# Final stage `gates_and_output`: building the per-strip gate diagonals is split between the vector and scalar engines, and the scalar engine's program is reordered to run strip by strip

A Trainium2 kernel in raw Bass, reviewed for correctness before it was run.

## The reference

~~~python
import numpy as np
import jax
import jax.numpy as jnp
def _softmax(x, axis=-1):
    return jax.nn.softmax(x, axis=axis)
def _gelu(x):
    return jax.nn.gelu(x, approximate=True)
def _silu(x):
    return jax.nn.silu(x)
def _sigmoid(x):
    return jax.nn.sigmoid(x)
def _layernorm(x, axis=-1, eps=1e-05):
    m = jnp.mean(x, axis=axis, keepdims=True)
    v = jnp.var(x, axis=axis, keepdims=True)
    return (x - m) / jnp.sqrt(v + eps)
def _scatter_add(tgt, idx, src, axis=0):
    return tgt.at[idx].add(src)
def _segment_sum(src, seg, n):
    return jax.ops.segment_sum(src, seg, n)
kernel_name = 'mk_metaformer_d2_conv_nchw256_r2_ea43e9'
def setup_inputs(seed: int=0):
    np.random.seed(seed)
    _w = jnp.asarray
    def _rec_inputs():
        import jax
        import jax.numpy as jnp
        _gk = jax.random.key(seed)
        x = -0.000125 + 0.9999 * jax.random.normal(jax.random.fold_in(_gk, 1), (8, 128, 64, 64), jnp.float32)
        return x
    x = _rec_inputs()
    def _L0_conv_setup():
        import jax, jax.numpy as jnp
        import numpy as np
        C = 128
        K = 7
        GC = 32
        G = C // GC
        RED = 4
        EPS = 1e-05
        key = jax.random.key(seed)
        ks = jax.random.split(key, 8)
        B, H, W = (8, 64, 64)
        Cr = C // RED
        x = jax.random.normal(ks[0], (B, C, H, W), jnp.float32)
        w1 = jax.random.normal(ks[1], (Cr, C), jnp.float32) * 0.05
        b1 = jax.random.normal(ks[2], (Cr,), jnp.float32) * 0.01
        bn_gamma = jnp.ones((Cr,), jnp.float32)
        bn_beta = jnp.zeros((Cr,), jnp.float32)
        bn_mean = jax.random.normal(ks[3], (Cr,), jnp.float32) * 0.1
        bn_var = jax.random.uniform(ks[4], (Cr,), jnp.float32, 0.5, 1.5)
        w2 = jax.random.normal(ks[5], (G * K * K, Cr), jnp.float32) * 0.05
        b2 = jax.random.normal(ks[6], (G * K * K,), jnp.float32) * 0.01
        return {'x': x, 'w1': w1, 'b1': b1, 'bn_gamma': bn_gamma, 'bn_beta': bn_beta, 'bn_mean': bn_mean, 'bn_var': bn_var, 'w2': w2, 'b2': b2}
    _L0_conv_all = _L0_conv_setup()
    _L0_conv_in = {k: v for k, v in _L0_conv_all.items() if k in ('w1', 'b1', 'bn_gamma', 'bn_beta', 'bn_mean', 'bn_var', 'w2', 'b2')}
    del _L0_conv_all
    def _L0_ffn_setup():
        import math
        import jax, jax.numpy as jnp
        import numpy as np
        CAPACITY_FACTOR = 1.25
        key = jax.random.key(seed)
        ks = jax.random.split(key, 5)
        B, L, D, F, E = (8, 4096, 128, 512, 8)
        h = jax.random.normal(ks[0], (B, L, D), dtype=jnp.float32)
        gate_w = jax.random.normal(ks[1], (D, E), dtype=jnp.float32) * 0.02
        gate_b = jnp.zeros((E,), dtype=jnp.float32)
        w1 = jax.random.normal(ks[2], (E, D, F), dtype=jnp.float32) * (1.0 / math.sqrt(D))
        b1 = jnp.zeros((E, F), dtype=jnp.float32)
        w2 = jax.random.normal(ks[3], (E, F, D), dtype=jnp.float32) * (1.0 / math.sqrt(F))
        b2 = jnp.zeros((E, D), dtype=jnp.float32)
        return {'h': h, 'gate_w': gate_w, 'gate_b': gate_b, 'w1': w1, 'b1': b1, 'w2': w2, 'b2': b2}
    _L0_ffn_all = _L0_ffn_setup()
    _L0_ffn_in = {k: v for k, v in _L0_ffn_all.items() if k in ('gate_w', 'gate_b', 'w1', 'b1', 'w2', 'b2')}
    del _L0_ffn_all
    def _L1_conv_setup():
        import jax, jax.numpy as jnp
        import numpy as np
        N, CIN, COUT, H, W = (32, 128, 128, 56, 56)
        key = jax.random.key(seed)
        k1, k2, k3 = jax.random.split(key, 3)
        x = jax.random.normal(k1, (N, CIN, H, W), dtype=jnp.float32)
        weight = jax.random.normal(k2, (COUT, CIN, 3, 3), dtype=jnp.float32) * 0.05
        bias = jax.random.normal(k3, (COUT,), dtype=jnp.float32)
        return {'x': x, 'weight': weight, 'bias': bias}
    _L1_conv_all = _L1_conv_setup()
    _L1_conv_in = {k: v for k, v in _L1_conv_all.items() if k in ('weight', 'bias')}
    del _L1_conv_all
    def _L1_ffn_setup():
        import jax, jax.numpy as jnp
        import numpy as np
        B, N, D = (16, 2048, 128)
        NUM_EXPERTS, TOP_K, HEADS = (4, 2, 4)
        N_EDGES = 524288
        LN_EPS = 1e-05
        def _layernorm(x, g, b):
            mu = x.mean(-1, keepdims=True)
            var = ((x - mu) ** 2).mean(-1, keepdims=True)
            return (x - mu) * jax.lax.rsqrt(var + LN_EPS) * g + b
        def _forward(x, edge_index, W_gat, att_src, att_dst, b_gat, ln_gamma, ln_beta, W1, b1, W2, b2):
            Bc, Nc, Dc = x.shape
            M = Bc * Nc
            x_flat = x.reshape(M, Dc)
            h = (x_flat @ W_gat).reshape(M, HEADS, NUM_EXPERTS)
            loops = jnp.arange(M, dtype=edge_index.dtype)
            src = jnp.concatenate([edge_index[0], loops])
            dst = jnp.concatenate([edge_index[1], loops])
            a_src = (h * att_src).sum(-1)
            a_dst = (h * att_dst).sum(-1)
            e = jax.nn.leaky_relu(a_src[src] + a_dst[dst], negative_slope=0.2)
            e_max = jax.ops.segment_max(e, dst, num_segments=M)
            ee = jnp.exp(e - e_max[dst])
            denom = jax.ops.segment_sum(ee, dst, num_segments=M)
            alpha = ee / (denom[dst] + 1e-16)
            msg = h[src] * alpha[:, :, None]
            agg = jax.ops.segment_sum(msg, dst, num_segments=M).reshape(M, HEADS * NUM_EXPERTS) + b_gat
            scores = _layernorm(agg, ln_gamma, ln_beta).reshape(M, HEADS, NUM_EXPERTS).mean(1)
            scores = scores.reshape(Bc, Nc, NUM_EXPERTS)
            topk_s, topk_i = jax.lax.top_k(scores, TOP_K)
            w = jax.nn.softmax(topk_s, axis=-1)
            out = jnp.zeros_like(x)
            for ei in range(NUM_EXPERTS):
                g = jnp.where(topk_i == ei, w, 0.0).sum(-1)
                hh = jax.nn.gelu(x @ W1[ei] + b1[ei], approximate=False)
                out = out + g[..., None] * (hh @ W2[ei] + b2[ei])
            return out
        key = jax.random.key(seed)
        ks = jax.random.split(key, 8)
        s = 0.05
        return {'x': jax.random.normal(ks[0], (B, N, D), jnp.float32), 'W_gat': jax.random.normal(ks[1], (D, HEADS * NUM_EXPERTS), jnp.float32) * s, 'att_src': jax.random.normal(ks[2], (HEADS, NUM_EXPERTS), jnp.float32) * s, 'att_dst': jax.random.normal(ks[3], (HEADS, NUM_EXPERTS), jnp.float32) * s, 'b_gat': jnp.zeros((HEADS * NUM_EXPERTS,), jnp.float32), 'ln_gamma': jnp.ones((HEADS * NUM_EXPERTS,), jnp.float32), 'ln_beta': jnp.zeros((HEADS * NUM_EXPERTS,), jnp.float32), 'W1': jax.random.normal(ks[4], (NUM_EXPERTS, D, 2 * D), jnp.float32) * s, 'b1': jnp.zeros((NUM_EXPERTS, 2 * D), jnp.float32), 'W2': jax.random.normal(ks[5], (NUM_EXPERTS, 2 * D, D), jnp.float32) * s, 'b2': jnp.zeros((NUM_EXPERTS, D), jnp.float32), 'edge_index': jax.random.randint(ks[6], (2, N_EDGES), 0, B * N, jnp.int32)}
    _L1_ffn_all = _L1_ffn_setup()
    _L1_ffn_in = {k: v for k, v in _L1_ffn_all.items() if k in ('W_gat', 'att_src', 'att_dst', 'b_gat', 'ln_gamma', 'ln_beta', 'W1', 'b1', 'W2', 'b2', 'edge_index')}
    del _L1_ffn_all
    return {'x': x, 'L0_conv_w1': _L0_conv_in['w1'], 'L0_conv_b1': _L0_conv_in['b1'], 'L0_conv_bn_gamma': _L0_conv_in['bn_gamma'], 'L0_conv_bn_beta': _L0_conv_in['bn_beta'], 'L0_conv_bn_mean': _L0_conv_in['bn_mean'], 'L0_conv_bn_var': _L0_conv_in['bn_var'], 'L0_conv_w2': _L0_conv_in['w2'], 'L0_conv_b2': _L0_conv_in['b2'], 'L0_ffn_gate_w': _L0_ffn_in['gate_w'], 'L0_ffn_gate_b': _L0_ffn_in['gate_b'], 'L0_ffn_w1': _L0_ffn_in['w1'], 'L0_ffn_b1': _L0_ffn_in['b1'], 'L0_ffn_w2': _L0_ffn_in['w2'], 'L0_ffn_b2': _L0_ffn_in['b2'], 'L1_conv_weight': _L1_conv_in['weight'], 'L1_conv_bias': _L1_conv_in['bias'], 'L1_ffn_W_gat': _L1_ffn_in['W_gat'], 'L1_ffn_att_src': _L1_ffn_in['att_src'], 'L1_ffn_att_dst': _L1_ffn_in['att_dst'], 'L1_ffn_b_gat': _L1_ffn_in['b_gat'], 'L1_ffn_ln_gamma': _L1_ffn_in['ln_gamma'], 'L1_ffn_ln_beta': _L1_ffn_in['ln_beta'], 'L1_ffn_W1': _L1_ffn_in['W1'], 'L1_ffn_b1': _L1_ffn_in['b1'], 'L1_ffn_W2': _L1_ffn_in['W2'], 'L1_ffn_b2': _L1_ffn_in['b2'], 'L1_ffn_edge_index': _L1_ffn_in['edge_index']}
def reference(x, L0_conv_w1, L0_conv_b1, L0_conv_bn_gamma, L0_conv_bn_beta, L0_conv_bn_mean, L0_conv_bn_var, L0_conv_w2, L0_conv_b2, L0_ffn_gate_w, L0_ffn_gate_b, L0_ffn_w1, L0_ffn_b1, L0_ffn_w2, L0_ffn_b2, L1_conv_weight, L1_conv_bias, L1_ffn_W_gat, L1_ffn_att_src, L1_ffn_att_dst, L1_ffn_b_gat, L1_ffn_ln_gamma, L1_ffn_ln_beta, L1_ffn_W1, L1_ffn_b1, L1_ffn_W2, L1_ffn_b2, L1_ffn_edge_index):
    import jax
    import jax.numpy as jnp
    def _L0_conv_ref(x, w1, b1, bn_gamma, bn_beta, bn_mean, bn_var, w2, b2):
        import jax, jax.numpy as jnp
        import numpy as np
        C = 128
        K = 7
        GC = 32
        G = C // GC
        RED = 4
        EPS = 1e-05
        B, Cc, H, W = x.shape
        t = jnp.einsum('bchw,oc->bohw', x, w1) + b1[None, :, None, None]
        scale = (bn_gamma / jnp.sqrt(bn_var + EPS))[None, :, None, None]
        t = (t - bn_mean[None, :, None, None]) * scale + bn_beta[None, :, None, None]
        t = jax.nn.relu(t)
        wt = jnp.einsum('bchw,oc->bohw', t, w2) + b2[None, :, None, None]
        wt = wt.reshape(B, G, K * K, H, W)
        pad = (K - 1) // 2
        xp = jnp.pad(x, ((0, 0), (0, 0), (pad, pad), (pad, pad)))
        xg = xp.reshape(B, G, GC, H + 2 * pad, W + 2 * pad)
        s = jnp.zeros((B, G, GC, H, W), x.dtype)
        for i in range(K):
            for j in range(K):
                s = s + wt[:, :, i * K + j][:, :, None] * xg[:, :, :, i:i + H, j:j + W]
        out = s * wt.sum(axis=2)[:, :, None]
        return out.reshape(B, Cc, H, W)
    def _L0_ffn_ref(h, gate_w, gate_b, w1, b1, w2, b2):
        import math
        import jax, jax.numpy as jnp
        import numpy as np
        CAPACITY_FACTOR = 1.25
        B, L, D = h.shape
        E = gate_w.shape[1]
        T = B * L
        C = max(1, math.ceil(CAPACITY_FACTOR * T / E))
        x = h.reshape(T, D)
        logits = x @ gate_w + gate_b
        probs = jax.nn.softmax(logits, axis=-1)
        idx = jnp.argmax(probs, axis=-1)
        prb = jnp.take_along_axis(probs, idx[:, None], axis=1)[:, 0]
        one_hot = jax.nn.one_hot(idx, E, dtype=jnp.float32)
        pos = (jnp.cumsum(one_hot, axis=0) * one_hot).sum(-1).astype(jnp.int32) - 1
        kept = pos < C
        pos_safe = jnp.where(kept, pos, C)
        buf = jnp.zeros((E, C, D), dtype=h.dtype).at[idx, pos_safe].set(x, mode='drop')
        hmid = jax.nn.relu(jnp.einsum('ecd,edf->ecf', buf, w1) + b1[:, None, :])
        ybuf = jnp.einsum('ecf,efd->ecd', hmid, w2) + b2[:, None, :]
        pos_g = jnp.minimum(pos, C - 1)
        y_tok = ybuf[idx, pos_g] * (prb * kept)[:, None]
        y = y_tok.reshape(B, L, D)
        y = jnp.nan_to_num(y, nan=0.0, posinf=10000.0, neginf=-10000.0)
        return y
    def _L1_conv_ref(x, weight, bias):
        import jax, jax.numpy as jnp
        import numpy as np
        N, CIN, COUT, H, W = (32, 128, 128, 56, 56)
        y = jax.lax.conv_general_dilated(x, weight, window_strides=(1, 1), padding=((1, 1), (1, 1)), dimension_numbers=('NCHW', 'OIHW', 'NCHW'))
        return jax.nn.relu(y + bias[None, :, None, None])
    def _L1_ffn_ref(x, W_gat, att_src, att_dst, b_gat, ln_gamma, ln_beta, W1, b1, W2, b2, edge_index):
        import jax, jax.numpy as jnp
        import numpy as np
        B, N, D = (16, 2048, 128)
        NUM_EXPERTS, TOP_K, HEADS = (4, 2, 4)
        N_EDGES = 524288
        LN_EPS = 1e-05
        def _layernorm(x, g, b):
            mu = x.mean(-1, keepdims=True)
            var = ((x - mu) ** 2).mean(-1, keepdims=True)
            return (x - mu) * jax.lax.rsqrt(var + LN_EPS) * g + b
        def _forward(x, edge_index, W_gat, att_src, att_dst, b_gat, ln_gamma, ln_beta, W1, b1, W2, b2):
            Bc, Nc, Dc = x.shape
            M = Bc * Nc
            x_flat = x.reshape(M, Dc)
            h = (x_flat @ W_gat).reshape(M, HEADS, NUM_EXPERTS)
            loops = jnp.arange(M, dtype=edge_index.dtype)
            src = jnp.concatenate([edge_index[0], loops])
            dst = jnp.concatenate([edge_index[1], loops])
            a_src = (h * att_src).sum(-1)
            a_dst = (h * att_dst).sum(-1)
            e = jax.nn.leaky_relu(a_src[src] + a_dst[dst], negative_slope=0.2)
            e_max = jax.ops.segment_max(e, dst, num_segments=M)
            ee = jnp.exp(e - e_max[dst])
            denom = jax.ops.segment_sum(ee, dst, num_segments=M)
            alpha = ee / (denom[dst] + 1e-16)
            msg = h[src] * alpha[:, :, None]
            agg = jax.ops.segment_sum(msg, dst, num_segments=M).reshape(M, HEADS * NUM_EXPERTS) + b_gat
            scores = _layernorm(agg, ln_gamma, ln_beta).reshape(M, HEADS, NUM_EXPERTS).mean(1)
            scores = scores.reshape(Bc, Nc, NUM_EXPERTS)
            topk_s, topk_i = jax.lax.top_k(scores, TOP_K)
            w = jax.nn.softmax(topk_s, axis=-1)
            out = jnp.zeros_like(x)
            for ei in range(NUM_EXPERTS):
                g = jnp.where(topk_i == ei, w, 0.0).sum(-1)
                hh = jax.nn.gelu(x @ W1[ei] + b1[ei], approximate=False)
                out = out + g[..., None] * (hh @ W2[ei] + b2[ei])
            return out
        return _forward(x, edge_index, W_gat, att_src, att_dst, b_gat, ln_gamma, ln_beta, W1, b1, W2, b2)
    def _gn(v, G=32, eps=1e-05):
        B_, C_, H_, W_ = v.shape
        g = v.reshape(B_, G, C_ // G, H_, W_)
        m = jnp.mean(g, axis=(2, 3, 4), keepdims=True)
        s = jnp.var(g, axis=(2, 3, 4), keepdims=True)
        return ((g - m) / jnp.sqrt(s + eps)).reshape(v.shape)
    def _ln_c(v, eps=1e-06):
        m = jnp.mean(v, axis=1, keepdims=True)
        s = jnp.var(v, axis=1, keepdims=True)
        return (v - m) / jnp.sqrt(s + eps)
    def _ln_t(v, eps=1e-05):
        m = jnp.mean(v, axis=-1, keepdims=True)
        s = jnp.var(v, axis=-1, keepdims=True)
        return (v - m) / jnp.sqrt(s + eps)
    def _to_tokens(v):
        B_, C_, H_, W_ = v.shape
        return v.reshape(B_, C_, H_ * W_).transpose(0, 2, 1)
    def _from_tokens(t, like):
        B_, C_, H_, W_ = like.shape
        return t.transpose(0, 2, 1).reshape(B_, C_, H_, W_)
    x = x + _L0_conv_ref(_ln_c(x), L0_conv_w1, L0_conv_b1, L0_conv_bn_gamma, L0_conv_bn_beta, L0_conv_bn_mean, L0_conv_bn_var, L0_conv_w2, L0_conv_b2)
    t = _to_tokens(x)
    t = t + _L0_ffn_ref(_ln_t(t), L0_ffn_gate_w, L0_ffn_gate_b, L0_ffn_w1, L0_ffn_b1, L0_ffn_w2, L0_ffn_b2)
    x = _from_tokens(t, x)
    x = x + _L1_conv_ref(_ln_c(x), L1_conv_weight, L1_conv_bias)
    t = _to_tokens(x)
    t = t + _L1_ffn_ref(_ln_t(t), L1_ffn_W_gat, L1_ffn_att_src, L1_ffn_att_dst, L1_ffn_b_gat, L1_ffn_ln_gamma, L1_ffn_ln_beta, L1_ffn_W1, L1_ffn_b1, L1_ffn_W2, L1_ffn_b2, L1_ffn_edge_index)
    x = _from_tokens(t, x)
    return x
_drawn_inputs = setup_inputs
def setup_inputs(seed=0):
    import zlib
    import numpy as np
    out = dict(_drawn_inputs(seed))
    spreads = {'L0_conv_bn_gamma': (1.0, 0.2),
     'L0_conv_bn_beta': (0.0, 0.1),
     'L0_ffn_gate_b': (0.0, 0.1),
     'L0_ffn_b1': (0.0, 0.8),
     'L0_ffn_b2': (0.0, 0.712),
     'L1_ffn_b_gat': (0.0, 0.1),
     'L1_ffn_ln_gamma': (1.0, 0.6),
     'L1_ffn_ln_beta': (0.0, 0.602),
     'L1_ffn_b1': (0.0, 0.464),
     'L1_ffn_b2': (0.0, 0.1)}
    factors = {'L0_conv_b1': 3.172, 'L1_ffn_att_src': 8.0, 'L1_ffn_att_dst': 8.0}
    for name, (base, spread) in spreads.items():
        noise = np.random.default_rng([zlib.crc32(name.encode()), seed]).standard_normal(out[name].shape)
        drawn = base * np.exp(spread * noise) if base else spread * noise
        out[name] = jnp.asarray(drawn.astype(out[name].dtype))
    for name, factor in factors.items():
        out[name] = (out[name] * factor).astype(out[name].dtype)
    return out
~~~

## The kernel before

This version passed the check below.

Parts that the change does not touch are left out, as marked.

~~~python
from contextlib import ExitStack
import numpy as np
import concourse.bass as bass
from concourse import mybir
ALU = mybir.AluOpType
ACT = mybir.ActivationFunctionType
AX = mybir.AxisListType
F32 = mybir.dt.float32
BF16 = mybir.dt.bfloat16
I32 = mybir.dt.int32
P = 128
B, H, W = 8, 64, 64
HW = H * W
M = B * HW
TILES = HW // P
NT = 512
LT = HW // NT
KS, G, CR = 7, 4, 32
TAPS = KS * KS
GC = P // G
OUT = 5
IN = OUT + KS - 1
PR = -(-H // OUT)
NP = PR * PR
PO = PR * OUT
PI = PO + KS - 1
KIN = IN * IN
NOUT = OUT * OUT
LEAD = (OUT - 1) * (IN + 1)
CAN = LEAD + KIN
NEDGE = 16 * M
FE = NEDGE // P
LP = P.bit_length() - 1
NHI = M // P
LF = FE.bit_length() - 1
BLOCK = 64
NBLOCK = NEDGE // BLOCK
# ... lines 38 to 48 left out
NETWORK = sort_network()
COST = {"sign": 2.4, "rows": 4.6, "both": 5.0, "turn": 0.1}
SORTED_A = sum(k <= LF for _, k, _ in NETWORK) - sum(kind == "turn" for kind, _, _ in NETWORK)
NTURN = 8
# ... lines 53 to 82 left out
CAP = -(-5 * M // (4 * E0))
SLOTS = E0 * CAP
TW = P + 1
NOWHERE = 1 << 17
def involution_and_routing(nc, scattered, x, x1, xb, yb, keep, edges, keys, sign, pick, ident, w):
    gates_all = keep
    with ExitStack() as ctx:
        sb = lambda n, s, d: ctx.enter_context(nc.sbuf_tensor(f"a_{n}", s, d))
        sems = []
        def sem(n):
            sems.append(ctx.enter_context(nc.semaphore(f"a_{n}")))
            return sems[-1]
        bank = [ctx.enter_context(nc.psum_tensor(f"a_bank{i}", [P, NT], F32)) for i in range(8)]
        TG = 3
        NG = -(-TILES // TG)
        CW = P + E0
# ... lines 99 to 136 left out
        PM = [bank[0], bank[4], bank[5]]
# ... lines 138 to 173 left out
        AHEAD = 22
# ... lines 175 to 177 left out
        NS = PR * len(cols)
# ... lines 179 to 230 left out
        def _(pool):
# ... lines 232 to 255 left out
            def patches(i, a):
# ... lines 257 to 259 left out
                nc.gpsimd.tensor_copy(
                    xq[a % 2].rearrange("p (b r c) -> p b r c", r=IN, c=IN),
                    bass.AP(tensor=rows.tensor, offset=rows.offset,
                            ap=[list(rows.ap[0]), [OUT, PR], [PI, IN], [1, IN]])).then_inc(patch_rows, 1)
            def scatter(i, first, last):
                for t in range(first, last):
                    nc.gpsimd.indirect_dma_start(
# ... lines 267 to 408 left out
        def _(act):
# ... lines 410 to 423 left out
            def patches(i, u):
# ... lines 425 to 428 left out
                nc.scalar.activation(xt[0:KIN, u % 3, 0:n].rearrange("p a b -> p (a b)"),
                                     bank[4 + u % 2][0:KIN, 0:n * P], ACT.Copy).then_inc(patch_act, 1)
            def sums(i, v):
                a, (b0, b1) = v // 3, cols[v % 3]
                act.wait_ge(sum_psum, NS * i + (v + 1))
                for g in range(G):
# ... lines 435 to 438 left out
                    last = nc.scalar.copy(dst, src)
                last.then_inc(sum_act, 1)
            act.wait_ge(setup, 12)
            act.wait_ge(setup_v, 3)
# ... lines 443 to 447 left out
            for i in range(B):
                for a in range(PR):
                    act.wait_ge(hid_psum, PR * i + (a + 1))
                    nc.scalar.activation(hid[0:CR, :, :, PR * a:PR * (a + 1)],
                                         bank[1 + a % 2][0:CR, 0:OUT * PO].rearrange("p (r b c) -> p r c b", r=OUT, c=OUT),
                                         ACT.Relu, bias=bn[:, 6:7], scale=bn[:, 5:6]).then_inc(hid_ready, 1)
                if i:
                    exp(i - 1)
                else:
                    act.wait_ge(setup, 13)
                for q in range(0, NB3, 2):
                    act.wait_ge(taps_psum, NB3 * i + (q + 1))
                    n = min(3, G * NOUT - 3 * q)
                    nc.scalar.activation(taps[0:KIN, :, 3 * q:3 * q + n],
                                         bank[q % 4][0:KIN, 0:n * NP].rearrange("p (k z) -> p z k", k=n),
                                         ACT.Copy).then_inc(taps_act, 1)
                if i:
                    act.wait_ge(slots_ready, i)
# ... lines 466 to 473 left out
                for q in range(NG):
# ... lines 475 to 480 left out
                    if q == 0:
                        act.wait_ge(x1_stored, 64 * (i + 1))
                    nc.scalar.activation(ht[:, TG * q:TG * q + n, 0:P], group(q)[:, :, 0:P], ACT.Copy).then_inc(tok_act, 1)
                act.wait_ge(tok_dve, NG * (i + 1))
                nc.scalar.activation(dev[:], se[:], ACT.Sqrt, bias=eps5[:], scale=1.0 / P).then_inc(tok_dev, 1)
            exp(B - 1)
        @block.vector
        def _(dve):
# ... lines 489 to 528 left out
            K = 23
# ... lines 530 to 629 left out
def experts(nc, y_stored, xb, yb, v, keys, sign, ident, w):
    NF = F0 // P
    STEPS = CAP // NT
    SLABS = E0 * STEPS
    with ExitStack() as ctx:
        sb = lambda n, s, d=F32: ctx.enter_context(nc.sbuf_tensor(f"b_{n}", s, d))
        sems = []
        def sem(n):
            sems.append(ctx.enter_context(nc.semaphore(f"b_{n}")))
            return sems[-1]
        bank = [ctx.enter_context(nc.psum_tensor(f"b_bank{i}", [P, NT], F32)) for i in range(8)]
# ... lines 641 to 664 left out
        SLAB_US = 8.3
# ... lines 666 to 683 left out
        def _(sp):
# ... lines 685 to 689 left out
            for n in range(SLABS):
                if n >= 4:
                    sp.wait_ge(turned, n - 3)
                    sp.wait_ge(homes, n - 3)
                sp.dma_start(tok[:, n % 4], xn[n]).then_inc(xload[n % 4], 16)
# ... lines 695 to 697 left out
                if n >= STEPS and n % STEPS == 6 and n // STEPS + 1 < E0:
                    sp.wait_ge(y_ready, n // STEPS * STEPS)
                    weights(n // STEPS + 1)
            sp.wait_ge(cleared, 64)
# ... lines 702 to 714 left out
        def _(pe):
            def turn(n):
# ... lines 717 to 719 left out
                for k in range(4):
                    mm = nc.tensor.transpose(bank[n % 2][:, k * P:(k + 1) * P], tok[:, n % 4, k, 0:P], ident[:])
                mm.then_inc(turned, 1)
            def key_turn(n, q):
                if n not in turn_at:
# ... lines 725 to 734 left out
            for n in range(SLABS + 1):
# ... lines 736 to 738 left out
                if n < SLABS:
                    s = n // STEPS % 2
                    if n % STEPS == 0:
                        pe.wait_ge(wload[s], 64 * (n // STEPS // 2 + 1))
                    pe.wait_ge(xt_ready, n + 1)
                    for f in range(NF):
# ... lines 745 to 764 left out
        def _(act):
            def cols(n):
                act.wait_ge(turned, n + 1)
                if n >= 2:
                    act.wait_ge(up_psum, NF * (n - 1))
                nc.scalar.activation(xt[:, n % 2], bank[n % 2][:], ACT.Copy).then_inc(xt_ready, 1)
            def key_copy(n, q):
                if n not in turn_at:
# ... lines 773 to 778 left out
            for n in range(SLABS):
# ... lines 780 to 782 left out
                for f in range(NF):
# ... lines 784 to 787 left out
                    nc.scalar.activation(hid[:, n % 2, f], bank[2 + m % 3][:], ACT.Relu,
                                         bias=b1[:, n // STEPS % 2, f:f + 1]).then_inc(up_ready, 1)
                    key_copy(n, f + 1)
                for q in range(NF + 1, NTURN):
# ... lines 792 to 798 left out
        def _(dve):
# ... lines 800 to 811 left out
            for n in range(SLABS):
# ... lines 813 to 816 left out
                if n % STEPS == 0:
                    dve.wait_ge(wload[s], 64 * (n // STEPS // 2 + 1))
                dve.wait_ge(xload[n % 4], 16 * (n // 4 + 1))
                nc.vector.tensor_scalar(home[:, n % 4], tok[:, n % 4, :, P], float(NOWHERE), None, ALU.add
# ... lines 821 to 824 left out
                nc.vector.tensor_tensor(y[:, n % 2], bank[5 + n % 2][:].rearrange("p (k d) -> p k d", d=P),
                                        b2[:, s].unsqueeze(1).broadcast_to([P, 4, P]), ALU.add).then_inc(y_ready, 1)
            dve.wait_ge(key_step, state["stage"])
        return sems, begun
NTL = M // P
K3 = 3
PC = W + K3 - 1
NH, NE = 4, 4
HF = NH * NE
ROW = HF + NH
N = M
RES = HF + 2 * NH
BIG = 1e30
SORT_US = 12.0
EARLY = 10
RANKED = (10, 13, 16, 20, 23, 26, 30, 33)
def combine_conv_sort(nc, x1, yb, x3, hn, rows, adst, v, ends, endtab, keep, pick, ident, w, edges, buf, sign, begun):
# ... lines 842 to 844 left out
    HALF = 2
    PAIRS = LT // HALF
    QT = TILES // PAIRS
    C = HF + 2 * NH
    with ExitStack() as ctx:
        sb = lambda n, s, d=F32: ctx.enter_context(nc.sbuf_tensor(f"c_{n}", s, d))
        sems = []
        def sem(n):
            sems.append(ctx.enter_context(nc.semaphore(f"c_{n}")))
            return sems[-1]
        ps = lambda n: ctx.enter_context(nc.psum_tensor(f"c_{n}", [P, NT], F32))
# ... lines 856 to 905 left out
        FIRST, LAST = -10, LT * B + 9
# ... lines 907 to 922 left out
        COUNT = len(NETWORK)
# ... lines 924 to 940 left out
        RANGES = RANKED[-1] + 3
# ... lines 942 to 951 left out
        PORTIONS = 4
        PART = BLOCK // PORTIONS
# ... lines 954 to 1431 left out
def partition_starts(nc, adst, dsts, v, ended):
    with ExitStack() as ctx:
        d0 = ctx.enter_context(nc.sbuf_tensor("v_d0", [P, 1], I32))
        a0 = ctx.enter_context(nc.sbuf_tensor("v_a0", [P, NH], F32))
        loaded, got, fixed = (ctx.enter_context(nc.semaphore(f"v_{n}")) for n in ("loaded", "got", "fixed"))
# ... lines 1437 to 1452 left out
COMP = HF + NH
# ... lines 1454 to 1468 left out
def edge_states(nc, passed, rows, srcs, cont, v, res, hn, ys, ident, att_src, w, nodes, adst):
    U, XG = 64, 12
    UP = U - XG
    TURNS = FE // (2 * U)
    CHUNKS = 2 * TURNS
    UPB, DNB = 2, 2
    HG, HS, PARTS = 8, NHI // 8, 2
    with ExitStack() as ctx:
        sb = lambda n, s, d=F32: ctx.enter_context(nc.sbuf_tensor(f"e_{n}", s, d))
        sem = lambda n: ctx.enter_context(nc.semaphore(f"e_{n}"))
        ps = lambda n, s: ctx.enter_context(nc.psum_tensor(f"e_{n}", s, F32))
# ... lines 1480 to 1522 left out
        STEP = NE
        TURN = 2 * STEP
# ... lines 1525 to 1618 left out
        def _(act):
# ... lines 1620 to 1624 left out
            def experts_of(i, s):
                def outputs(n):
                    e = n % NE
                    act.wait_ge(down_psum, TURN * i + (n + 1))
                    if e == 0:
                        act.wait_ge(y_stored[s], 16 * i + 16)
                    nc.scalar.activation(y[:, s, e], bank[UPB + n % DNB][:], ACT.Copy).then_inc(y_ready, 1)
                for n in range(s * STEP, (s + 1) * STEP):
                    for f in range(NF1):
# ... lines 1634 to 1666 left out
        def _(pool):
            nc.gpsimd.iota(lowi[:], pattern=[[P, HG]], base=0, channel_multiplier=1).then_inc(made, 1)
            nc.gpsimd.iota(highi[:], pattern=[[1, HS]], base=0, channel_multiplier=0).then_inc(made, 1)
            pool.sem_inc(rows_free, 2)
            with pool.Fori(0, TURNS) as i:
# ... lines 1672 to 1682 left out
        def _(dve):
# ... lines 1684 to 1695 left out
            nc.vector.tensor_scalar(codei[:, 1, 0:CHUNKS], looked_up, (HG * P).bit_length() - 1, None,
                                    ALU.logical_shift_right).then_inc(init, 1)
            dve.wait_ge(made, 2)
            nc.vector.tensor_copy(lows[:], lowi[:])
            nc.vector.tensor_copy(highs[:], highi[:])
# ... lines 1701 to 1717 left out
            K = 18
            with dve.Fori(0, TURNS) as i:
                for s in range(2):
# ... lines 1721 to 1738 left out
                    link(nc.vector.tensor_tensor(aprod[:], row[:, s, UP:, 0:HF],
                                                 att[:].unsqueeze(1).broadcast_to([P, XG, HF]), ALU.mult))
                    link(nc.vector.tensor_reduce(row[:, s, UP:, HF:],
                                                 aprod[:].rearrange("p u (h e) -> p u h e", e=NE), AX.X, ALU.add))
# ... lines 1743 to 1746 left out
                    for h in range(NH):
                        last = nc.vector.tensor_tensor_scan(dst[:, 1:, h], same[:, s], vd[:, s, :, h],
                                                            dst[:, 0, h:h + 1], ALU.mult, ALU.add)
                    link(last)
                    dve.sem_inc(slot_free, 1)
                    dve.wait_ge(gath[s], 16 * UP * i + 16 * UP)
# ... lines 1753 to 1757 left out
                    for h in range(NH):
                        last = nc.vector.tensor_tensor_scan(mx[:, 1:, h], neg[:], lrel[:, :, h], mx[:, 0, h:h + 1],
                                                            ALU.add, ALU.max)
                    link(last)
                    link(nc.vector.tensor_tensor(dx[:, 0], mx[:, 0:U], neg[:].unsqueeze(2).broadcast_to([P, U, NH]),
                                                 ALU.add))
                    link(nc.vector.tensor_tensor(dx[:, 0], dx[:, 0], mx[:, 1:], ALU.subtract))
# ... lines 1765 to 1769 left out
                    link(nc.vector.tensor_tensor(msg[:], row[:, s, :, 0:HF].rearrange("p u (h e) -> p u h e", e=NE),
                                                 ex[:, 1].unsqueeze(3).broadcast_to([P, U, NH, NE]), ALU.mult))
                    dve.sem_inc(rows_free, 1)
                    for c in range(COMP):
                        h = c // NE if c < HF else c - HF
                        add = msg[:, :, c // NE, c % NE] if c < HF else weight[:, :, h]
                        last = nc.vector.tensor_tensor_scan(st[:, s, :, c], ex[:, 0, :, h], add,
                                                            st[:, 1 - s, U - 1, c:c + 1], ALU.mult, ALU.add)
                    link(last)
                    dve.sem_inc(st_ready, 1)
                    assert link.n == K, link.n
def join_partitions(nc, res, dsts, endtab, ident):
    with ExitStack() as ctx:
        sb = lambda n, s, d=F32: ctx.enter_context(nc.sbuf_tensor(f"j_{n}", s, d))
        sem = lambda n: ctx.enter_context(nc.semaphore(f"j_{n}"))
        ps = ctx.enter_context(nc.psum_tensor("j_ps", [P, NT], F32))
        pb = ctx.enter_context(nc.psum_tensor("j_pb", [P, NT], F32))
# ... lines 1787 to 1803 left out
        mn = sb("mn", [P, COMP])
        made, loaded, chain, asked, got = sem("made"), sem("loaded"), sem("chain"), sem("asked"), sem("got")
        turned, exps, exped = sem("turned"), sem("exps"), sem("exped")
        block = ctx.enter_context(nc.Block())
        @block.sync
        def _(sp):
# ... lines 1810 to 1812 left out
            sp.dma_start(di[:, 2:3], dsts[:, 0:1], **slow).then_inc(loaded, 16)
            sp.wait_ge(made, 1)
            sp.dma_start(di[1:P, 1:2], dsts[0:P - 1, FE - 1:FE], **slow).then_inc(loaded, 16)
        @block.gpsimd
        def _(pool):
            nc.gpsimd.memset(di[:, 1:2], -1).then_inc(made, 1)
            nc.gpsimd.iota(first[:], pattern=[[0, 1]], base=0, channel_multiplier=FE).then_inc(made, 1)
            pool.wait_ge(asked, 1)
            nc.gpsimd.indirect_dma_start(place[:], None, endtab, bass.IndirectOffsetOnAxis(ap=gi[:, 0:1], axis=0)
# ... lines 1822 to 1830 left out
        def _(pe):
            pe.wait_ge(made, 2)
            pe.wait_ge(exps, 1)
            for k in range(3):
                mm = nc.tensor.transpose(ps[0:COMP, k * P:(k + 1) * P], x3[:, k], ident[:])
            mm.then_inc(turned, 1)
            pe.wait_ge(exps, 3)
            nc.tensor.transpose(pb[:, 0:COMP], xc[:, 0:P], ident[0:COMP, 0:COMP])
            nc.tensor.transpose(pb[:, COMP:2 * COMP], mc[:, 0:P], ident[0:COMP, 0:COMP]).then_inc(turned, 1)
        @block.scalar
        def _(act):
# ... lines 1842 to 1846 left out
        def _(dve):
            link = Chain(dve, chain)
            by_head = lambda a: a.rearrange("p (h e) -> p h e", e=NE)
            dve.wait_ge(made, 2)
            dve.wait_ge(loaded, 64)
            nc.vector.tensor_copy(gi[:, 0:1], di[:, 2:3]).then_inc(asked, 1)
            link(nc.vector.tensor_copy(df[:], di[:]))
            nc.vector.tensor_copy(x3[:, 0], ends[:, 0:COMP])
            nc.vector.tensor_copy(by_head(x3[:, 1, 0:HF]), ends[:, COMP:].unsqueeze(2).broadcast_to([P, NH, NE]))
            nc.vector.tensor_copy(x3[:, 1, HF:], ends[:, COMP:])
            nc.vector.tensor_copy(x3[:, 2], df[:, 0:1].broadcast_to([P, COMP])).then_inc(exps, 1)
            dve.wait_ge(turned, 1)
            nc.vector.memset(mc[:, 0:1], -BIG)
            nc.vector.memset(xc[:, 0:1], 0.0)
# ... lines 1861 to 1878 left out
            link(nc.vector.tensor_tensor(pf[:, 2:3], df[:, 1:2], df[:, 2:3], ALU.is_equal))
            link(nc.vector.tensor_tensor(pf[:, 1:2], pf[:, 1:2], pf[:, 2:3], ALU.mult))
            link(nc.vector.tensor_scalar(pf[:, 1:2], pf[:, 1:2], -2.0 * NEDGE, 2.0 * NEDGE, ALU.mult, ALU.add))
            link(nc.vector.tensor_tensor(pf[:, 0:1], pf[:, 0:1], pf[:, 1:2], ALU.add))
            nc.vector.tensor_copy(gi[:, 1:2], pf[:, 0:1])
            dve.wait_ge(turned, 2)
            link(nc.vector.tensor_copy(fr[:], pb[:, 0:2 * COMP].rearrange("p (k c) -> p k c", k=2)))
            dve.wait_ge(got, 32)
            nc.vector.tensor_copy(by_head(d2[:, 0, 0:HF]), rr[:, COMP:].unsqueeze(2).broadcast_to([P, NH, NE]))
            link(nc.vector.tensor_copy(d2[:, 0, HF:], rr[:, COMP:]))
            link(nc.vector.tensor_tensor(mn[:], d2[:, 0], fr[:, 1], ALU.max))
            link(nc.vector.tensor_tensor(d2[:, 0], d2[:, 0], mn[:], ALU.subtract))
            nc.vector.tensor_tensor(d2[:, 1], fr[:, 1], mn[:], ALU.subtract).then_inc(exps, 1)
            dve.wait_ge(exped, 2)
            link(nc.vector.tensor_tensor(new[:, 0:COMP], rr[:, 0:COMP], d2[:, 0], ALU.mult))
            link(nc.vector.tensor_tensor(d2[:, 1], d2[:, 1], fr[:, 0], ALU.mult))
            link(nc.vector.tensor_tensor(new[:, 0:COMP], new[:, 0:COMP], d2[:, 1], ALU.add))
            nc.vector.tensor_copy(new[:, COMP:], mn[:, HF:COMP]).then_inc(asked, 1)
def gates_and_output(nc, x3, ys, y, res, nodes, ends, ident, w):
    last_i, _, has = ends
    RING, DEEP, BANKS, LAG = 6, 3, 4, 2
    T = TILES
    with ExitStack() as ctx:
        sb = lambda n, s, d=F32: ctx.enter_context(nc.sbuf_tensor(f"f_{n}", s, d))
        sem = lambda n: ctx.enter_context(nc.semaphore(f"f_{n}"))
        acc = [ctx.enter_context(nc.psum_tensor(f"f_acc{i}", [P, NT], F32)) for i in range(BANKS)]
        bank = [ctx.enter_context(nc.psum_tensor(f"f_bank{i}", [P, NT], F32)) for i in range(2)]
        unit = ctx.enter_context(nc.psum_tensor("f_unit", [P, NT], F32))
        xo = sb("xo", [P, 2, HW])
        ye = sb("ye", [P, RING, NE, NT])
        diag = sb("diag", [P, DEEP, K1 * NE, P])
        gt = sb("gt", [P, 2, K1, P])
        b2 = sb("b2", [P, P])
        mine = sb("mine", [P, T])
        strips, ranks = sb("strips", [P, LT]), sb("ranks", [P, K1])
        bias = sb("bias", [P, LT, P])
        g = sb("g", [P, B * T, NE])
        st = sb("st", [P, B * T, RES])
        tr, td = node_tables(nodes)
        par = sb("par", [P, 3, HF])
        e4 = sb("e4", [P, NE])
        es, mh, mn, d0, d1, den = (sb(n, [P, T, NH]) for n in ("es", "mh", "mn", "d0", "d1", "den"))
        agg, tmp = sb("agg", [P, T, HF]), sb("tmp", [P, T, HF])
        hb, mean, var, m1, m2, i1 = (sb(n, [P, T]) for n in ("hb", "mean", "var", "m1", "m2", "i1"))
        made, consts, chain, asks, exped = (sem(n) for n in ("made", "consts", "chain", "asks", "exped"))
        got = [sem(f"got{n}") for n in range(B)]
        x_loaded = [sem(f"image_loaded{s}") for s in range(2)]
        y_loaded = [sem(f"experts_loaded{s}") for s in range(RING)]
        gates_ready, gates_psum, gates_turned = sem("gates_ready"), sem("gates_psum"), sem("gates_turned")
        diag_ready, out_psum, out_ready = sem("diag_ready"), sem("out_psum"), sem("out_ready")
        stored = [sem(f"stored{s}") for s in range(2)]
        STEPS = B * LT
        block = ctx.enter_context(nc.Block())
        @block.sync
        def _(sp):
            def load(n):
                sp.dma_start(xo[:, n % 2], x3[n]).then_inc(x_loaded[n % 2], 16)
            def store(n):
                sp.wait_ge(out_ready, LT * (n + 1))
                sp.dma_start(y[n], xo[:, n % 2]).then_inc(stored[n % 2], 16)
            sp.dma_start(b2[:], w["b2"]).then_inc(consts, 16)
            for k, n in enumerate(("b_gat", "ln_gamma", "ln_beta")):
                sp.dma_start(par[:, k], w[n].broadcast_to([P, HF])).then_inc(consts, 16)
            for r in range(STEPS):
                n, t = divmod(r, LT)
                if r >= RING:
                    sp.wait_ge(out_psum, r - RING + 1)
                sp.dma_start(ye[:, r % RING], ys[r]).then_inc(y_loaded[r % RING], 16)
                if r in (1, 3):
                    load(r // 2)
                if t == 0 and n >= 2:
                    store(n - 2)
                if t == 3 and n >= 2:
                    sp.wait_ge(stored[n % 2], 16 * (n // 2))
                    load(n)
# ... lines 1954 to 1958 left out
        def _(pool):
            nc.gpsimd.iota(e4[:], pattern=[[1, NE]], base=-NE, channel_multiplier=0,
                           allow_small_or_imprecise_dtypes=True).then_inc(made, 1)
            for n in range(B):
                for t in range(n * T, (n + 1) * T):
                    nc.gpsimd.indirect_dma_start(st[:, t], None, res,
                                                 bass.IndirectOffsetOnAxis(ap=last_i[:, t:t + 1], axis=0)
                                                 ).then_inc(got[n], 16)
            for n in range(B):
                pool.wait_ge(got[n], 16 * T)
        @block.tensor
        def _(pe):
            def gates(n):
                pe.wait_ge(gates_ready, n + 1)
                if n >= 2:
                    pe.wait_ge(gates_turned, n - 1)
                nc.tensor.transpose(bank[n % 2][:, 0:P], g[:, n * T:(n + 1) * T].rearrange("p t e -> p (t e)"),
                                    ident[:]).then_inc(gates_psum, 1)
            def share(r):
                n, c = divmod(r, LT)
                pe.wait_ge(diag_ready, r + 1)
                pe.wait_ge(y_loaded[r % RING], 16 * (r // RING + 1))
                if r >= BANKS:
                    pe.wait_ge(out_ready, r - BANKS + 1)
                if c == 0:
                    pe.wait_ge(gates_turned, n + 1)
                nc.tensor.matmul(acc[r % BANKS][:], bias[:, c], gt[:, n % 2].rearrange("p k j -> p (k j)"),
                                 start=True, stop=False)
                for k in range(K1):
                    t = slice(k * P, (k + 1) * P)
                    for e in range(NE):
                        mm = nc.tensor.matmul(acc[r % BANKS][:, t], ye[:, r % RING, e, t],
                                              diag[:, r % DEEP, NE * k + e], start=False,
                                              stop=(k == K1 - 1 and e == NE - 1))
                mm.then_inc(out_psum, 1)
            pe.wait_ge(made, 5)
            for r in range(STEPS):
                if r % LT == 0:
                    gates(r // LT)
                share(r)
        @block.scalar
        def _(act):
            for n in range(B):
                act.wait_ge(asks, 3 * n + 1)
                nc.scalar.activation(d0[:], d0[:], ACT.Exp)
                nc.scalar.activation(d1[:], d1[:], ACT.Exp).then_inc(exped, 1)
                act.wait_ge(asks, 3 * n + 2)
                nc.scalar.activation(var[:], var[:], ACT.Sqrt).then_inc(exped, 1)
                act.wait_ge(asks, 3 * n + 3)
                nc.scalar.activation(m2[:], m2[:], ACT.Exp).then_inc(exped, 1)
                act.wait_ge(gates_psum, n + 1)
                if n == 0:
                    act.wait_ge(made, 4)
                if n >= 2:
                    act.wait_ge(out_psum, LT * (n - 1))
                for k in range(K1):
                    last = nc.scalar.activation(gt[:, n % 2, k], bank[n % 2][:, 0:P], ACT.Copy, scale=ranks[:, k:k + 1])
                last.then_inc(gates_turned, 1)
        @block.vector
        def _(dve):
            tt, ts = nc.vector.tensor_tensor, nc.vector.tensor_scalar
            heads = lambda a: a.rearrange("p t (h e) -> p t h e", e=NE)
            link = Chain(dve, chain)
            A4, A16 = [P, T, NH], [P, T, HF]
            per_node = lambda a, s=A4: a[:].unsqueeze(2).broadcast_to(s)
            bh = lambda a: a[:].unsqueeze(3).broadcast_to([P, T, NH, NE])
            by_feature = lambda j: par[:, j].unsqueeze(1).broadcast_to(A16)
            be = e4[:].unsqueeze(1).broadcast_to(A4)
            def top(scores, best, hot):
                yield link(nc.vector.tensor_reduce(best[:], scores[:], AX.X, ALU.max))
                yield link(tt(hot[:], scores[:], per_node(best), ALU.is_equal))
                yield link(tt(hot[:], hot[:], be, ALU.mult))
                yield link(nc.vector.tensor_reduce(i1[:], hot[:], AX.X, ALU.min))
                yield link(tt(hot[:], be, per_node(i1), ALU.is_equal))
            def node_gates(n):
                c = slice(n * T, (n + 1) * T)
                hs = has[:, c]
                yield link(tt(es[:], tr[:, c, HF:], td[:, c], ALU.add))
                yield link(nc.vector.scalar_tensor_tensor(out=es[:], in0=es[:], scalar=0.2, in1=es[:], op0=ALU.mult,
                                                          op1=ALU.max))
                yield link(ts(hb[:], hs, BIG, -BIG, ALU.mult, ALU.add))
                dve.wait_ge(got[n], 16 * T)
                yield link(tt(mh[:], st[:, c, COMP:], hs.unsqueeze(2).broadcast_to(A4), ALU.mult))
                yield link(tt(mh[:], mh[:], per_node(hb), ALU.add))
                yield link(tt(mn[:], mh[:], es[:], ALU.max))
                yield link(tt(d0[:], mh[:], mn[:], ALU.subtract))
                yield tt(d1[:], es[:], mn[:], ALU.subtract).then_inc(asks, 1)
                dve.wait_ge(exped, 3 * n + 1)
                yield link(tt(den[:], st[:, c, HF:COMP], d0[:], ALU.mult))
                yield link(tt(den[:], den[:], d1[:], ALU.add))
                yield link(ts(den[:], den[:], 1e-16, None, ALU.add))
                yield link(nc.vector.reciprocal(den[:], den[:]))
                yield link(tt(heads(agg[:]), heads(st[:, c, 0:HF]), bh(d0), ALU.mult))
                yield link(tt(heads(tmp[:]), heads(tr[:, c, 0:HF]), bh(d1), ALU.mult))
                yield link(tt(agg[:], agg[:], tmp[:], ALU.add))
                yield link(tt(heads(agg[:]), heads(agg[:]), bh(den), ALU.mult))
                yield link(tt(agg[:], agg[:], by_feature(0), ALU.add))
                yield link(nc.vector.tensor_reduce(mean[:], agg[:], AX.X, ALU.add))
                yield link(ts(mean[:], mean[:], 1.0 / HF, None, ALU.mult))
                yield link(tt(agg[:], agg[:], per_node(mean, A16), ALU.subtract))
                yield link(tt(tmp[:], agg[:], agg[:], ALU.mult))
                yield link(nc.vector.tensor_reduce(var[:], tmp[:], AX.X, ALU.add))
                yield ts(var[:], var[:], 1.0 / HF, 1e-5, ALU.mult, ALU.add).then_inc(asks, 1)
                dve.wait_ge(exped, 3 * n + 2)
                yield link(nc.vector.reciprocal(var[:], var[:]))
                yield link(tt(agg[:], agg[:], per_node(var, A16), ALU.mult))
                yield link(tt(agg[:], agg[:], by_feature(1), ALU.mult))
                yield link(tt(agg[:], agg[:], by_feature(2), ALU.add))
                yield link(nc.vector.tensor_reduce(es[:], agg[:].rearrange("p t (h e) -> p t e h", e=NE), AX.X,
                                                   ALU.add))
                yield link(ts(es[:], es[:], 1.0 / NH, None, ALU.mult))
                yield from top(es, m1, d0)
                yield link(nc.vector.scalar_tensor_tensor(out=mh[:], in0=d0[:], scalar=-BIG, in1=es[:], op0=ALU.mult,
                                                          op1=ALU.add))
                yield from top(mh, m2, d1)
                yield tt(m2[:], m2[:], m1[:], ALU.subtract).then_inc(asks, 1)
                dve.wait_ge(exped, 3 * n + 3)
                yield link(ts(m1[:], m2[:], 1.0, None, ALU.add))
                yield link(nc.vector.reciprocal(m1[:], m1[:]))
                yield link(tt(m2[:], m2[:], m1[:], ALU.mult))
                yield link(tt(d0[:], d0[:], per_node(m1), ALU.mult))
                yield link(tt(d1[:], d1[:], per_node(m2), ALU.mult))
                yield tt(g[:, c], d0[:], d1[:], ALU.add).then_inc(gates_ready, 1)
            def spread(r):
                if r >= DEEP:
                    dve.wait_ge(out_psum, r - DEEP + 1)
                wide = [P, K1 * NE, P]
                tt(diag[:, r % DEEP], unit[:, 0:P].unsqueeze(1).broadcast_to(wide),
                   g[:, K1 * r:K1 * (r + 1)].rearrange("p t e -> p (t e)").unsqueeze(2).broadcast_to(wide),
                   ALU.mult).then_inc(diag_ready, 1)
            def out(r):
                n, t = divmod(r, LT)
                dve.wait_ge(out_psum, r + 1)
                if t == 0:
                    dve.wait_ge(x_loaded[n % 2], 16 * (n // 2 + 1))
                c = slice(t * NT, (t + 1) * NT)
                tt(xo[:, n % 2, c], xo[:, n % 2, c], acc[r % BANKS][:], ALU.add).then_inc(out_ready, 1)
            nc.vector.tensor_reduce(mine[:], ident[:].rearrange("p (t e) -> p t e", e=NE), AX.X, ALU.add).then_inc(made, 1)
            nc.vector.tensor_copy(unit[:, 0:P], ident[:])
            dve.wait_ge(made, 2)
            nc.vector.tensor_reduce(strips[:], mine[:].rearrange("p (c k) -> p c k", k=K1), AX.X, ALU.add).then_inc(made, 1)
            nc.vector.tensor_reduce(ranks[:], mine[:].rearrange("p (c k) -> p k c", k=K1), AX.X, ALU.add).then_inc(made, 1)
            dve.wait_ge(made, 4)
            dve.wait_ge(consts, 64)
            tt(bias[:], b2[:].unsqueeze(1).broadcast_to([P, LT, P]), strips[:].unsqueeze(2).broadcast_to([P, LT, P]),
               ALU.mult).then_inc(made, 1)
            SHARE = 6
            turn = node_gates(0)
            for r in range(STEPS):
                n, t = divmod(r, LT)
                if t == 0:
                    for _ in turn:
                        pass
                    dve.wait_ge(gates_ready, n + 1)
                    turn = node_gates(n + 1) if n + 1 < B else iter(())
                spread(r)
                for _ in range(SHARE):
                    next(turn, None)
                if r >= LAG:
                    out(r - LAG)
            for r in range(STEPS - LAG, STEPS):
                out(r)
def metaformer(nc, x, y, w):
    scratch = lambda n, s, d=F32: nc.dram_tensor(n, s, d, kind="Internal").ap()
# ... lines 2123 to 2132 left out
    with ExitStack() as ctx:
        keep = lambda n, s, d: ctx.enter_context(nc.sbuf_tensor(f"keep_{n}", s, d))
        pick = keep("pick", [P, LT, LT], F32)
        made = ctx.enter_context(nc.semaphore("ident_made"))
        ident = keep("ident", [P, P], F32)
        with nc.Block() as block:
            @block.gpsimd
            def _(pool):
                nc.gpsimd.memset(ident[:], 0.0).then_inc(made, 1)
                pool.wait_ge(made, 1)
                nc.gpsimd.affine_select(out=ident[:], in_=ident[:], compare_op=ALU.not_equal, fill=1.0, base=0,
                                        pattern=[[-1, P]], channel_multiplier=1).then_inc(made, 1)
                pool.wait_ge(made, 2)
        gates0 = keep("gates0", [P, NTL + TILES], F32)
        last_i, first_i = keep("last_i", [P, NTL + 2 * TILES], I32), keep("first_i", [P, NTL], I32)
        has = keep("has", [P, NTL], F32)
        sign = keep("sign", [P, LP + 1], F32)
        passed, scattered = (ctx.enter_context(nc.semaphore(n)) for n in ("passed", "scattered"))
        y_stored = [ctx.enter_context(nc.semaphore(f"rows_stored{s}")) for s in range(2)]
        with ExitStack() as sorting:
            keys = [sorting.enter_context(nc.sbuf_tensor(f"keys{z}", [P, FE], F32)) for z in range(2)]
# ... lines 2154 to 2168 left out
def kernel(**inputs):
# ... lines 2170 to 2174 left out
    weights = {
# ... lines 2176 to 2183 left out
        "gates": {"b2": np.tile(f1("b2"), (TILES, 1)), **{n: row(f1(n)) for n in ("b_gat", "ln_gamma", "ln_beta")}},
# ... lines 2185 to 2188 left out
    def put(name, v):
        arrays[name] = np.ascontiguousarray(v)
        return nc.dram_tensor(name, arrays[name].shape, mybir.dt.from_np(arrays[name].dtype),
# ... lines 2192 to 2196 left out
    y = nc.dram_tensor("out_y", (B, P, HW), F32, kind="ExternalOutput").ap()
# ... lines 2198 to 2201 left out
~~~

## The change

The vector engine is the busy engine of the last stage, because for every strip it expands sixteen gate columns into diagonal blocks as well as computing the next image's gates and adding the result. The change gives the last of the four token tiles of each strip (`OWN = (K1 - 1) * NE` onwards) to the scalar engine, which scales the identity in `unit` by one gate column per expert. A new semaphore `diag_act` tells the tensor engine that this share is ready. The scalar engine's exponentials and square root for the next image are placed between its strips at c = 1, 4 and 7, where the vector engine should just have asked for them.

~~~diff
--- before.py
+++ after.py
@@ -1896,8 +1896,9 @@
             nc.vector.tensor_copy(new[:, COMP:], mn[:, HF:COMP]).then_inc(asked, 1)
 def gates_and_output(nc, x3, ys, y, res, nodes, ends, ident, w):
     last_i, _, has = ends
     RING, DEEP, BANKS, LAG = 6, 3, 4, 2
+    OWN = (K1 - 1) * NE
     T = TILES
     with ExitStack() as ctx:
         sb = lambda n, s, d=F32: ctx.enter_context(nc.sbuf_tensor(f"f_{n}", s, d))
         sem = lambda n: ctx.enter_context(nc.semaphore(f"f_{n}"))
@@ -1924,8 +1925,9 @@
         got = [sem(f"got{n}") for n in range(B)]
         x_loaded = [sem(f"image_loaded{s}") for s in range(2)]
         y_loaded = [sem(f"experts_loaded{s}") for s in range(RING)]
         gates_ready, gates_psum, gates_turned = sem("gates_ready"), sem("gates_psum"), sem("gates_turned")
+        diag_act = sem("diag_act")
         diag_ready, out_psum, out_ready = sem("diag_ready"), sem("out_psum"), sem("out_ready")
         stored = [sem(f"stored{s}") for s in range(2)]
         STEPS = B * LT
         block = ctx.enter_context(nc.Block())
@@ -1976,8 +1978,9 @@
                                     ident[:]).then_inc(gates_psum, 1)
             def share(r):
                 n, c = divmod(r, LT)
                 pe.wait_ge(diag_ready, r + 1)
+                pe.wait_ge(diag_act, r + 1)
                 pe.wait_ge(y_loaded[r % RING], 16 * (r // RING + 1))
                 if r >= BANKS:
                     pe.wait_ge(out_ready, r - BANKS + 1)
                 if c == 0:
@@ -1997,24 +2000,47 @@
                     gates(r // LT)
                 share(r)
         @block.scalar
         def _(act):
-            for n in range(B):
+            def first_exps(n):
                 act.wait_ge(asks, 3 * n + 1)
                 nc.scalar.activation(d0[:], d0[:], ACT.Exp)
                 nc.scalar.activation(d1[:], d1[:], ACT.Exp).then_inc(exped, 1)
+            def root(n):
                 act.wait_ge(asks, 3 * n + 2)
                 nc.scalar.activation(var[:], var[:], ACT.Sqrt).then_inc(exped, 1)
+            def last_exp(n):
                 act.wait_ge(asks, 3 * n + 3)
                 nc.scalar.activation(m2[:], m2[:], ACT.Exp).then_inc(exped, 1)
+            def turned(n):
                 act.wait_ge(gates_psum, n + 1)
                 if n == 0:
                     act.wait_ge(made, 4)
                 if n >= 2:
                     act.wait_ge(out_psum, LT * (n - 1))
                 for k in range(K1):
                     last = nc.scalar.activation(gt[:, n % 2, k], bank[n % 2][:, 0:P], ACT.Copy, scale=ranks[:, k:k + 1])
                 last.then_inc(gates_turned, 1)
+            def spread(r):
+                if r >= DEEP:
+                    act.wait_ge(out_psum, r - DEEP + 1)
+                for e in range(NE):
+                    last = nc.scalar.activation(diag[:, r % DEEP, OWN + e], unit[:, 0:P], ACT.Copy,
+                                                scale=g[:, K1 * r + K1 - 1, e:e + 1])
+                last.then_inc(diag_act, 1)
+            ASKED = {1: first_exps, 4: root, 7: last_exp}
+            act.wait_ge(made, 2)
+            for step in (first_exps, root, last_exp):
+                step(0)
+            for r in range(STEPS):
+                n, c = divmod(r, LT)
+                if c == 0:
+                    act.wait_ge(gates_ready, n + 1)
+                spread(r)
+                if c == 0:
+                    turned(n)
+                if n + 1 < B and c in ASKED:
+                    ASKED[c](n + 1)
         @block.vector
         def _(dve):
             tt, ts = nc.vector.tensor_tensor, nc.vector.tensor_scalar
             heads = lambda a: a.rearrange("p t (h e) -> p t h e", e=NE)
@@ -2081,11 +2107,11 @@
                 yield tt(g[:, c], d0[:], d1[:], ALU.add).then_inc(gates_ready, 1)
             def spread(r):
                 if r >= DEEP:
                     dve.wait_ge(out_psum, r - DEEP + 1)
-                wide = [P, K1 * NE, P]
-                tt(diag[:, r % DEEP], unit[:, 0:P].unsqueeze(1).broadcast_to(wide),
-                   g[:, K1 * r:K1 * (r + 1)].rearrange("p t e -> p (t e)").unsqueeze(2).broadcast_to(wide),
+                wide = [P, OWN, P]
+                tt(diag[:, r % DEEP, 0:OWN], unit[:, 0:P].unsqueeze(1).broadcast_to(wide),
+                   g[:, K1 * r:K1 * (r + 1)].rearrange("p t e -> p (t e)")[:, 0:OWN].unsqueeze(2).broadcast_to(wide),
                    ALU.mult).then_inc(diag_ready, 1)
             def out(r):
                 n, t = divmod(r, LT)
                 dve.wait_ge(out_psum, r + 1)
~~~

## The check

The check is the build for the chip, then a run in the instruction-level simulator with its race detector on. The run must end, and the outputs must be finite and agree with the reference within bounds. The ways it can end:

A. it passes
B. a data race: two accesses to the same memory (SBUF, PSUM or DRAM) that nothing orders, a PSUM bank conflict among them
C. a semaphore race: a wait that different increments can meet, or an increment or clear that is not ordered with a wait and can change what the wait sees
D. deadlock or hang: instructions wait on each other for ever, whether the build finds the cycle, the simulator stops, or the run times out
E. NaN or inf turns up in an output or on the way
F. wrong values: finite, but they differ from the reference by more than the check allows
G. a read of memory that was never written or still holds another tile's data, or an access out of bounds
H. the build refuses the kernel: no space, an operand or instruction that the hardware rules do not allow, or a check of the builder such as low-precision accumulation
I. the chip stops the program with an error

## The review, before the run

**`unit`, the place trusted least.** `unit` is a PSUM tensor, `psum_tensor("f_unit", [P, NT], F32)`, which is one full bank. Before the change only the vector engine touched it.

Now the vector `spread(r)` reads `unit[:, 0:P]` for 12 blocks, and the scalar `spread(r)` reads the same columns on all 128 partitions four times. Both are released by the same event, `wait_ge(out_psum, r - DEEP + 1)`. For r < 3 they are released by the same `gates_ready` with no `out_psum` wait.

At the first strip no semaphore passes between the two spreads. `diag_ready` and `diag_act` both go only to the tensor engine. The vector read covers 1536 elements, well over a microsecond at one element per cycle. The four scalar reads of 128 elements can fall inside that window.

The Trainium skill's PSUM page says two engines may not access one bank and quadrant at the same time. It includes scalar reads against vector reads, and says the reads can return wrong data. Seven of eight banks are allocated, so a private copy was possible but is absent. If the detector counts reads against reads, this is reported at the first strip.

**Write of `unit` before the scalar read: safe.** `act.wait_ge(made, 2)` does not cover it, since `mine` raises `made` before `tensor_copy(unit...)`. The scalar engine's later waits on `asks` and `gates_ready` are met only by vector instructions issued after that copy.

**`made`: safe.** The iota and `mine` give 2. `strips` comes after `dve.wait_ge(made, 2)`, so no other pair can satisfy the new wait.

**`diag`: safe.** The vector engine writes columns 0:12 and the scalar engine writes 12 to 15, which are disjoint. `NE * k + e` at k = 3 gives the same 12 to 15. Both writers wait for `out_psum` ≥ r−2, so the matmuls of strip r−3 have finished. The tensor engine waits for r+1 on both semaphores, and each rises once per strip.

**`g`: safe.** The largest tile index is 4·63+3 = 255 of 256. The scalar engine waits `gates_ready` ≥ n+1 at c = 0, and later images write other columns.

**`gt` and `bank`: safe.** `turned(n)` still waits `gates_psum` ≥ n+1 and `out_psum` ≥ 8(n−1). `gates(n)` still waits `gates_turned` ≥ n−1.

**Deadlock: none found.** `node_gates` signals `asks` at yields 8, 23 and 41, and six yields run per strip.
- The vector engine stops for `exped` in strips 1, 3 and 6. The scalar engine serves it after its own spreads 1, 4 and 7.
- For strip 3, the scalar spread 8n+4 needs `out_psum` 8n+2. That is share(8n+1), which needs `diag_ready` 8n+2 (already given) and `out_ready` 8n−2 (given at strip 8n−1).
- For strip 6, spread 8n+7 needs share(8n+4), hence `out_ready` 8n+1, given at strip 8n+2.
- For strip 1, spread 8n+1 needs share(8n−2), already required by the vector engine's own `out(8n-2)`.
- At c = 0 the order is spread, then `turned`. The transpose itself waits only for `gates_ready` and an older `gates_turned`, and the shares ahead of it on the tensor engine need only earlier spreads, additions, `turned` calls and loads, so there is no cycle.
- The loads run six strips ahead and do not close a cycle.

**Counts: safe.** `exped` rises three times per image in the same order as before. Image 0 is served before the loop, and `n + 1 < B` stops the last image.

**Shapes and numerics: safe.** The sliced broadcast is [P, 12, P]. Copy with a [P, 1] scale from PSUM already exists in `turned`. Zero or one times a finite gate gives the same values as before.

The data flow is sound. What remains is the unsynchronised sharing of one PSUM bank.

A 0.33, B 0.58, C 0.02, D 0.03, E 0.005, F 0.015, G 0.005, H 0.01, I 0.005

Forecast: B

## The result

The version failed with a data race.

~~~text
PsumBankConflict: PSUM bank conflict (core 0): Activation READ(f_unit) and the earlier DVE READ(f_unit) both use PSUM bank 6, partitions 0-31, and nothing orders them: the earlier instruction is DVE instruction #7356 and engine Activation is only synchronized with DVE instructions through #7355. Two engines may not access one 2048-byte PSUM bank within the same 32-partition quadrant at the same time, reads included and whether or not their bytes overlap (here partitions 0-127 on DVE and 0-127 on Activation): the bank is one single-ported RAM per partition and the hardware does not arbitrate. On trn2 the NEFF runs to completion and NRT reports TRAINIUM_NC_ERROR_TYPE_PSUM_COLLISION (NRT_EXEC_COMPLETED_WITH_ERR, code 1004), a colliding read can return corrupted data and a colliding Activation or DVE write is mostly dropped; measured for every pairing of a PE write, an Activation read or write and a DVE read or write in one block, clean across quadrants and across banks. Order the two with a semaphore wait, or put them on different banks. (neuron-cc's scheduler fences such pairs, in a pass concourse does not run; Tile serializes the accesses to each PSUM bank.)
Prior Instruction I-31684 : DVE TensorTensor wait:S[f_gates_ready]>=1 out=[dt.float32@f_diag_set:[[6144, 128], [1, 1536]]] in=[dt.float32@f_unit_set:[[512, 128], [0, 12], [1, 128]], dt.float32@f_g_set:[[1024, 128], [1, 12], [0, 128]]] op=AluOpType.mult  update:S[f_diag_ready]++1
Current Instruction I-31159 : ACT Activation wait:S[f_gates_ready]>=1 out=[dt.float32@f_diag_set+1536:[[6144, 128], [1, 128]]] in=[dt.float32@f_unit_set:[[512, 128], [1, 128]], 0, dt.float32@f_g_set+12:[[1024, 128], [1, 1]], 0] func=ActivationFunctionType.Copy 
~~~

## The repair

A later version passed the same check. Against the failing version:

~~~diff
--- before.py
+++ after.py
@@ -2018,22 +2018,23 @@
                 if n >= 2:
                     act.wait_ge(out_psum, LT * (n - 1))
                 for k in range(K1):
                     last = nc.scalar.activation(gt[:, n % 2, k], bank[n % 2][:, 0:P], ACT.Copy, scale=ranks[:, k:k + 1])
                 last.then_inc(gates_turned, 1)
             def spread(r):
                 if r >= DEEP:
                     act.wait_ge(out_psum, r - DEEP + 1)
                 for e in range(NE):
-                    last = nc.scalar.activation(diag[:, r % DEEP, OWN + e], unit[:, 0:P], ACT.Copy,
+                    last = nc.scalar.activation(diag[:, r % DEEP, OWN + e], ident[:], ACT.Copy,
                                                 scale=g[:, K1 * r + K1 - 1, e:e + 1])
                 last.then_inc(diag_act, 1)
-            ASKED = {1: first_exps, 4: root, 7: last_exp}
+            act.wait_ge(made, 2)
+            ASKED = {1: first_exps, 3: root, 6: last_exp}
             act.wait_ge(made, 2)
             for step in (first_exps, root, last_exp):
                 step(0)
             for r in range(STEPS):
                 n, c = divmod(r, LT)
                 if c == 0:
                     act.wait_ge(gates_ready, n + 1)
                 spread(r)
                 if c == 0:
~~~

## Why

The fault is in the pair of functions named `spread`, which now run on two engines over one PSUM tensor. `unit = ctx.enter_context(nc.psum_tensor("f_unit", [P, NT], F32))` is a whole 2 KiB bank on all 128 partitions. The vector engine reads `unit[:, 0:P].unsqueeze(1).broadcast_to(wide)`. The change made the scalar engine read the same `unit[:, 0:P]` in `nc.scalar.activation(diag[:, r % DEEP, OWN + e], unit[:, 0:P], ACT.Copy, ...)`.

Nothing orders the two reads. At r = 0 the `out_psum` wait is skipped on both engines because r < `DEEP`. Both start once `gates_ready` reaches 1, and the tool prints `wait:S[f_gates_ready]>=1` on both instructions. Their completion signals, `diag_ready` and `diag_act`, go only to `pe.wait_ge(...)` in `share`.

The trip can be read off the operands.
- The vector instruction writes `f_diag_set` at offset 0 and reads `f_g_set` from offset 0, which is `K1 * r` = 0, so r = 0.
- The scalar instruction writes `f_diag_set+1536`, which is slot 0, block 12 of 128 columns. It reads `f_g_set+12`, which is tile 3, expert 0. That is r = 0, e = 0.

The scalar engine is synchronised through vector instruction #7355 and the conflicting read is #7356. This fits #7355 being the addition into `g` that raises `gates_ready`, followed directly by `spread(0)`. That match is inferred, since the message does not name #7355.

Bank 6 follows from the allocation order: four `acc` banks, two `bank` banks, then `unit`. The destinations in `diag` are disjoint, but they were never the problem. The rule is about the shared source bank.

The line of the repair that matters replaces `unit[:, 0:P]` with `ident[:]` in the scalar `spread`. `ident` is the SBUF tensor that `nc.vector.tensor_copy(unit[:, 0:P], ident[:])` copied into `unit`, so the values are identical. It is already complete, because a whole earlier block writes it. The scalar engine no longer touches bank 6 and the vector engine becomes its only user. This is a cure: the shared access is gone, and the two engines still work side by side.

The other edits do not touch the conflict.
- The added `act.wait_ge(made, 2)` repeats a line that is still there two lines later, so it adds no ordering.
- `ASKED` going from `{1, 4, 7}` to `{1, 3, 6}` moves when the scalar engine answers. `node_gates` signals `asks` at yields 8, 23 and 41. At six yields per strip those fall in strips 1, 3 and 6, so each answer now comes in the strip that asked.

The evidence leaves the schedule open. The failing run stopped at its first conflict, so it does not show that the `{1, 4, 7}` schedule would have run to the end, and the version that passed had also changed it. By the review's dependency trace, keeping `{1, 4, 7}` with only the `ident[:]` edit should not deadlock (not run).

## On a chip

Yes, it could do harm on a chip: the Trainium skill's PSUM page reports scalar-read against vector-read collisions on one bank and quadrant raising the error in every measured execution, with colliding readers mostly getting wrong data and the run ending with status 1004. Wrong identity values here would go into `diag` and from there into the output matmuls. Whether these two reads would overlap in time on a chip was not run, but both are released by the same semaphore value.

## The review in hindsight

The review forecast B and named the place, the engines and the first strip. The step that decided it was asking who else reads `unit` rather than stopping at the disjoint columns of `diag`. It then followed the semaphores: "`diag_ready` and `diag_act` both go only to the tensor engine."

One weakness is the hedge "If the detector counts reads against reads", with 0.33 left on a pass. The review had just cited a page that includes scalar reads against vector reads, so the rule itself was not in doubt. Only the checker's coverage was.

Its deadlock trace for `{1, 4, 7}` is neither confirmed nor refuted, because the run stopped before that schedule was exercised.

## What to carry to other kernels

When work is split between two engines, list the shared inputs as well as the outputs. An input in PSUM is not free to share: a scalar read and a vector read of one bank in one 32-partition quadrant need an order between them, even though neither writes. Being released by the same semaphore value does not order two engines with each other, and signals that only a third engine waits on do not either, unless that engine in turn signals one of them before its access. Reading the constant from an SBUF copy on the second engine, with the write of that copy ordered before the read, removes this bank conflict without serialising the two.
